# A change to a kernel

A Trainium2 kernel in raw Bass. Each change is traced through the code before it is run; then its result is given, and at the end why.

## The inputs

From the reference program:

~~~python
kernel_name = 'mk_lm_tower_d1_tok_ids1024_r4_c66f20'
~~~

The reference program's inputs, by name, type and shape:

~~~text
x: int32 [8, 512]
L0_tok_weight: float32 [8000, 256]
L0_attn_W_qkv: float32 [768, 256]
L0_attn_W_o: float32 [256, 256]
L0_ffn_gate_w: float32 [8, 256]
L0_ffn_expert_w: float32 [8, 256, 256]
~~~

## The kernel

This version passes the check below. Parts that the changes do not touch are left out, as marked.

~~~python
from contextlib import ExitStack
import numpy as np
import concourse.bass as bass
from concourse import mybir
F32 = mybir.dt.float32
BF16 = mybir.dt.bfloat16
I32 = mybir.dt.int32
U32 = mybir.dt.uint32
ALU = mybir.AluOpType
ACT = mybir.ActivationFunctionType
AX = mybir.AxisListType
P = 128
HEADS = 16
HEAD_DIM = 16
PAIRS = HEAD_DIM // 2
# ... lines 16 to 18 left out
GROUP = 4
TERMS = [(0, 0), (0, 1), (0, 2), (1, 0), (1, 1), (2, 0)]
TROWS = len(TERMS) * HEAD_DIM
MROWS = 3
class Seq:
    def __init__(self, c, q=None):
        self.c, self.q = c, q
        self.index = c if q is None else 2 * q + c
        self.parity = c % 2
    def plus(self, n):
        return Seq(self.c + n, self.q)
class Signal:
    def __init__(self, sem, per, primed=0):
        self.sem, self.per, self.primed = sem, per, primed
    def due(self, s, n):
        return s.q is not None or s.c * self.per + n > 0
    def at(self, s, n):
        value = s.c * self.per + n + self.primed
        assert value > 0, "nothing to wait for, or prime it"
        return value if s.q is None else s.index * self.per + (n + self.primed)
def tower(nc, x, weight, w_qk, w_v, w_o, w_gate, w_exp, rope, ident, identb, mask, tables, out):
    B, S, _ = out.shape
    DEPTH, D = weight.shape
    C = D // P
    T = S // P
    E = w_gate.shape[2]
    G = HEADS // GROUP
# ... lines 46 to 49 left out
    RT = 8
# ... lines 51 to 59 left out
    N1, N2 = len(U1), len(U2)
# ... lines 61 to 65 left out
    YB = (2, 3)
    with ExitStack() as ctx:
        def sb(name, shape, dt=F32):
            return ctx.enter_context(nc.sbuf_tensor(name, shape, dt))
        def signal(name, per, primed=0):
            return Signal(ctx.enter_context(nc.semaphore(name)), per, primed)
        wqk = sb("wqk", [P, C, 4, P])
        wv = sb("wv", [P, C, D])
        wo = sb("wo", [P, C, D])
# ... lines 75 to 77 left out
        idf = sb("idf", [P, P])
# ... lines 79 to 81 left out
        before = sb("before", [P, 2, P], BF16)
# ... lines 83 to 91 left out
        xn = sb("xn", [P, T, D])
        xnT = sb("xnT", [P, C, S])
        turn = sb("turn", [P, 4, S])
        qk = sb("qk", [P, 2, 2, S])
        parts = sb("parts", [P, 3, 2, 2, S], BF16)
        qs = [sb(f"qs{p}", [TROWS + MROWS, HEADS, S], BF16) for p in range(2)]
        ks = [sb(f"ks{p}", [TROWS + MROWS, HEADS, S], BF16) for p in range(2)]
        VN = T * HEADS * 2 * HEAD_DIM
        vbuf = sb("vbuf", [P, max(2 * VN, RT * W)])
        vaug = [vbuf[:, p * VN:(p + 1) * VN].rearrange("p (i h d) -> p i h d", i=T, h=HEADS)
                for p in range(2)]
        negm = sb("negm", [P, 2, T, GROUP])
        mrest = sb("mrest", [P, 2, T, GROUP])
        mparts = sb("mparts", [P, 2, T, MROWS, GROUP], BF16)
# ... lines 106 to 115 stand in the diff
        xr = sb("xr", [P, T, W])
        xn2 = xr[:, :, 0:D]
# ... lines 118 to 123 left out
        tw = turn[0:1, :, 0:NT * E]
        tn = qk[0:1, 0, :, :].rearrange("p a s -> p (a s)")[:, 0:8 * NT].rearrange("p (a n) -> p a n", n=NT)
# ... lines 126 to 132 stand in the diff
        consts = signal("front_consts", 0)
        consts2 = signal("later_consts", 0)
# ... lines 135 to 144 left out
        xt_rdy = signal("xT_ready", C)
        qk_ps = signal("qk_in_psum", 4)
        v_ps = signal("v_in_psum", 2)
        v_rdy = signal("v_ready", 2)
        turned = signal("rope_products", 8)
        roped = signal("rope_sums", 4)
        high = signal("high_parts", 2)
        less = signal("rests", 2)
        middle = signal("middle_parts", 2)
        low = signal("low_parts", 2)
        stacked = signal("stacked", 16 * 4 * len(TERMS))
# ... lines 156 to 159 left out
        mt_ps = signal("maxT_in_psum", G)
        mt_rdy = signal("maxT_ready", G)
        m_in = [signal(f"max_rows_in{p}", 16 * G // 2) for p in range(2)]
        s2_ps = signal("scoresT_in_psum", A2)
        exped = signal("exp_done", A2)
# ... lines 165 to 174 stand in the diff
        xn2_rdy = signal("xn2_ready", T)
        x2_ps = signal("x2T_in_psum", C)
        x2_rdy = signal("x2T_ready", C)
        g_ps = signal("gates_in_psum", 1, 1)
# ... lines 179 to 181 left out
        r_step = signal("route_step", 6, 1)
# ... lines 183 to 191 left out
        y_ps = signal("y_in_psum", RT, 2)
        y_rdy = signal("y_ready", RT, 2)
        y_out = [signal(f"y{u}_scattered", 16) for u in range(RT)]
        waited = signal("waited", 0)
# ... lines 196 to 212 left out
            return probs[:, k % RING, 0:n * w].rearrange("p (h w) -> p h w", w=w)
        def value(sig, rd, n):
# ... lines 215 to 220 stand in the diff
        def tile_no(rd, u):
            return rd[0] * RT + u if rd[1] is None else rd[1] * RT + (rd[0] * RT + u)
        def later_tiles(engine, tile):
# ... lines 224 to 228 left out
        def misc(m):
            return MB + m % 2
        @block.sync
        def _(sp):
            sp.dma_start(ids_all[:, 0:B, :], x).then_inc(ids_in.sem, 16)
            for dst, src in ((idf, ident), (wqk, w_qk), (trig, rope), (wv, w_v)):
                sp.dma_start(dst[:], src).then_inc(consts.sem, 16)
            for dst, src in ((idb, identb), (causal, mask[0]), (rank, mask[1]),
                             (before, tables[0]), (cnt, tables[1]), (tok, tables[2]), (tab, tables[3]), (wg, w_gate)):
# ... lines 238 to 257 stand in the diff
                sp.wait_ge(rows_in.sem, rows_in.at(f, 16 * T))
                sp.dma_start(res[f.parity][:, :, :], emb[f.parity][:, :, :]).then_inc(res_in.sem, 16)
# ... lines 260 to 287 stand in the diff
                    sp.wait_ge(routed.sem, routed.at(b, 16 * T))
                    sp.sem_inc(xr_free.sem, 1)
            schedule(sp, start, body, lambda s: None)
            def load(rd, u):
                row = sp.value_load(tiles[0:1, 0, bass.ds(tile_no(rd, u), 1)], min_val=0, max_val=E * CAP)
                if rd != (0, None):
                    sp.wait_ge(y_out[u].sem, value(y_out[u], rd, 0))
                sp.dma_start(xin[:, u, :], routed_rows[bass.ds(row, P), :]).then_inc(tile_in[u].sem, 16)
            sp.wait_ge(ta_step.sem, N_TA)
# ... lines 297 to 302 stand in the diff
                    sp.dma_start(routed_rows[E * CAP:E * CAP + P, :], pad).then_inc(padded.sem, 16)
                if n == NA - 3:
                    sp.wait_ge(tb_step.sem, 2)
                    for e in range(E // 2):
                        pad_rows(sp, e)
                load((n // RT, None), n % RT)
            sp.wait_ge(routed.sem, B * routed.per)
            sp.wait_ge(padded.sem, 16 * (E + 1))
            sp.wait_ge(tb_step.sem, N_TB)
            later_tiles(sp, load)
            for u in range(RT):
                sp.wait_ge(y_out[u].sem, NT // RT * 16)
        @block.gpsimd
        def _(pool):
# ... lines 317 to 338 left out
            def rope_sum(f, t, eo):
                pool.wait_ge(turned.sem, turned.at(f, 4 * t + eo + 3))
                if t == 0:
                    if low.due(f, 0):
                        pool.wait_ge(low.sem, low.at(f, 0))
                nc.gpsimd.tensor_tensor(qk[:, t, eo, :], turn[:, 2 * eo, :], turn[:, 2 * eo + 1, :],
                                        ALU.add if eo else ALU.subtract).then_inc(roped.sem, 1)
# ... lines 346 to 361 left out
            def base_tile(k, i):
                pool.wait_ge(xn2_rdy.sem, xn2_rdy.at(k, i + 1))
                nc.gpsimd.tensor_tensor(xr[:, i, D:2 * D], h2[:, i, :], xn2[:, i, :],
                                        ALU.add).then_inc(base.sem, 1)
            def route(k, i):
                if i == 0:
                    pool.wait_ge(p_rdy.sem, p_rdy.at(k, 1))
                    pool.wait_ge(base.sem, base.at(k, T))
                    pool.sem_inc(waited.sem, 1)
                nc.gpsimd.indirect_dma_start(
                    out=routed_rows, in_=xr[:, i, :], in_offset=None,
                    out_offset=bass.IndirectOffsetOnAxis(ap=pos[:, 1, i:i + 1].bitcast(U32), axis=0),
                    bounds_check=E * CAP - 1, oob_is_err=False).then_inc(routed.sem, 16)
            def start(s):
                f, n = s.plus(1), s.plus(2)
                for m in (f, n):
# ... lines 378 to 386 stand in the diff
                    mask_unit(s, t // N2, t % N2)
                    if not last:
# ... lines 389 to 392 left out
                            gather(n, t - 1)
                        if t in (6, 7):
# ... lines 395 to 416 stand in the diff
                nc.gpsimd.indirect_dma_start(
                    out=out_rows, in_=y[:, u, :], in_offset=None,
                    out_offset=bass.IndirectOffsetOnAxis(ap=xin[:, u, 2 * D:2 * D + 1].bitcast(U32), axis=0),
                    bounds_check=B * S - 1, oob_is_err=False).then_inc(y_out[u].sem, 16)
# ... lines 421 to 434 left out
        def _(act):
            def copy(dst, src, done):
                nc.scalar.activation(dst, src, ACT.Copy).then_inc(done.sem, 1)
            def xT(n, c):
# ... lines 439 to 452 stand in the diff
                    act.wait_ge(stacked.sem, stacked.at(f, 0))
                copy(parts[:, 0, t, :, :], qk[:, t, :, :], high)
            def middle_part(f, t):
                act.wait_ge(less.sem, less.at(f, t + 1))
                copy(parts[:, 1, t, :, :], qk[:, t, :, :], middle)
            def max_row(s, g, bank):
                act.wait_ge(mt_ps.sem, mt_ps.at(s, g + 1))
                used = m_in[g % 2]
                if used.due(s, 16 * (g // 2)):
                    act.wait_ge(used.sem, used.at(s, 16 * (g // 2)))
                copy(mrow[:, g % 2, :], ps[0:MROWS * GROUP, bank, 0:S // 2].bitcast(BF16), mt_rdy)
            def exp_unit(s, g, k):
# ... lines 465 to 469 left out
                if pv_done.due(s, last_use):
                    act.wait_ge(pv_done.sem, pv_done.at(s, last_use))
                nc.scalar.activation(probs[:, n % RING, 0:w], ps[:, S2B + n % 2, 0:w], ACT.Exp,
# ... lines 473 to 492 stand in the diff
                xT(f, 1)
                act.wait_ge(s_init.sem, N_INIT)
                for t in range(2):
# ... lines 496 to 501 stand in the diff
                xT(n, 0)
                xT(n, 1)
            def body(s, first, last):
                f, n = s.plus(1), s.plus(2)
                for t in range(A2):
                    g, k = t // N2, t % N2
                    exp_unit(s, g, k)
                    if k == 3 and not (first and g == 0):
                        out_T(s if g else s.plus(-1), (g - 1) % G)
                    if k == 5 and g < G - 1:
                        max_row(s, g + 1, misc((2, 8, 13)[g]))
                    if not last:
                        if t == 8:
# ... lines 515 to 535 stand in the diff
                copy(xinT[:, u % 2, :, :].rearrange("p c n -> p (c n)"), ps[:, u % 2, 0:D], xi_rdy)
            def tiles_T(a, b):
                for n in range(a, b):
                    tile_T((n // RT, None), n % RT)
            def end(s):
# ... lines 541 to 551 stand in the diff
                act.wait_ge(tb_step.sem, 2)
                for x_ in range(E // 2):
                    pad_rows(act, E // 2 + x_)
                    tiles_T(13 + x_, 14 + x_)
# ... lines 556 to 559 left out
        def _(dve):
            for p in range(2):
                nc.vector.memset(vaug[p], 1.0).then_inc(s_init.sem, 1)
            for sig in (n_step[1], r_step, h2_rdy, y_rdy):
                dve.sem_inc(sig.sem, sig.primed)
# ... lines 565 to 612 left out
            def products(f, t, x_):
                dve.wait_ge(qk_ps.sem, qk_ps.at(f, 2 * t + x_ + 1))
                if roped.due(f, 2 * t):
                    dve.wait_ge(roped.sem, roped.at(f, 2 * t))
                for eo in range(2):
                    nc.vector.tensor_tensor(turn[:, 2 * eo + x_, :], ps[:, misc(4 * t + x_), :],
                                            trig[:, (eo + x_) % 2, :], ALU.mult).then_inc(turned.sem, 1)
# ... lines 620 to 627 left out
            def split_max(s, g):
                dve.wait_ge(s1_max.sem, s1_max.at(s, (g + 1) * N1))
# ... lines 630 to 634 left out
                nc.vector.tensor_tensor(r, m, q[:, :, 0, :], ALU.subtract).then_inc(m_step.sem, 1)
                dve.wait_ge(m_step.sem, m_step.at(s, 3 * g + 2))
# ... lines 637 to 657 stand in the diff
                dve.wait_ge(res_in.sem, res_in.at(k, 16))
# ... lines 659 to 665 stand in the diff
            def choose(s):
                k = s.plus(-1)
                dve.wait_ge(g_ps.sem, g_ps.at(k, 1))
                sc = ps[:, misc(18), 0:T * E].rearrange("p (i e) -> p i e", e=E)
# ... lines 670 to 683 left out
            def positions(s):
# ... lines 685 to 689 left out
                bank = misc(18)
# ... lines 691 to 697 left out
                nc.vector.tensor_tensor(slot[:, 1, :, :], slot[:, 0, :, :], onehot[:, :, :], ALU.mult)\
                    .then_inc(r_step.sem, 1)
                dve.wait_ge(r_step.sem, r_step.at(k, 5))
                nc.vector.tensor_reduce(pos[:, 0, :], slot[:, 1, :, :], AX.X, ALU.add).then_inc(r_step.sem, 1)
                dve.wait_ge(r_step.sem, r_step.at(k, 6))
# ... lines 703 to 706 left out
            def start(s):
                f, n = s.plus(1), s.plus(2)
                for piece in range(11):
                    front_norm(f, piece)
                dve.wait_ge(consts.sem, 16 * N_CONST)
# ... lines 712 to 717 stand in the diff
                                            ALU.subtract).then_inc(less.sem, 1)
                for t in range(2):
                    dve.wait_ge(middle.sem, middle.at(f, t + 1))
                    nc.vector.tensor_tensor(parts[:, 2, t, :, :], qk[:, t, :, :], parts[:, 1, t, :, :],
                                            ALU.subtract).then_inc(low.sem, 1)
                dve.wait_ge(consts2.sem, 16 * N_CONST2)
# ... lines 724 to 729 left out
            def body(s, first, last):
                f, b, n = s.plus(1), s.plus(-1), s.plus(2)
                for t in range(A1):
                    if not last or t + LEAD < A1:
                        maximum(*ahead(s, t))
                    if t % N1 == 3 and not (last and t // N1 == G - 1):
                        split_max(*ahead(s, t)[0:2])
# ... lines 737 to 761 stand in the diff
            starts = cut(0, E)
            fills = cut(E, 32)
# ... lines 764 to 835 left out
            def tile_sum(rd, u):
                dve.wait_ge(y_ps.sem, value(y_ps, rd, u + 1))
                nc.vector.tensor_tensor(y[:, u, :], ps[:, YB[u % 2], 0:D], xin[:, u, D:2 * D],
                                        ALU.add).then_inc(y_rdy.sem, 1)
            def tile_sums(a, b):
                for n in range(a, b):
                    tile_sum((n // RT, None), n % RT)
# ... lines 843 to 849 stand in the diff
                residual(e, 1)
                for piece in range(11):
                    back_norm(s, piece)
                    if piece in (1, 3, 5, 7, 8, 9):
# ... lines 854 to 862 left out
                tile_sums(14, NA)
            schedule(dve, start, body, end)
# ... lines 865 to 871 stand in the diff
                for i in range(T):
                    mm = pe.transpose(ps[:, bank, i * P:(i + 1) * P], src[:, i, c * P:(c + 1) * P], idf[:, :])
                mm.then_inc(done.sem, 1)
            def turn_xn(n, c):
                pe.wait_ge(xn_rdy.sem, xn_rdy.at(n, T))
                turn_rows(xn, misc(23 + 2 * c), c, xt_ps)
            def project_qk(f, n, c):
                mm = pe.matmul(ps[:, misc((0, 1, 4, 5)[n]), :], wqk[:, c, n, :], xnT[:, c, :],
                               start=(c == 0), stop=(c == C - 1))
                if c == C - 1:
                    mm.then_inc(qk_ps.sem, 1)
            def tokens_by(src, w, bank, tile, done):
                for c in range(C):
                    mm = pe.matmul(ps[:, bank, tile % 2 * D:(tile % 2 + 1) * D], src[:, c, tile * P:(tile + 1) * P],
                                   w[:, c, :], start=(c == 0), stop=(c == C - 1))
                if tile % 2:
                    mm.then_inc(done.sem, 1)
            def turn_max(s, g, bank):
                pe.wait_ge(m_rdy.sem, m_rdy.at(s, g + 1))
                view = ps[0:MROWS * GROUP, bank, 0:S // 2].bitcast(BF16)
                for i in range(T):
# ... lines 893 to 903 stand in the diff
                w = (i + 1) * P
                bank = S1B + at % 3
                if at == 0:
                    pe.wait_ge(stacked.sem, stacked.at(s, stacked.per))
# ... lines 908 to 911 left out
                for x_ in range(n):
# ... lines 913 to 915 left out
                    mm = pe.matmul(ps[:, bank, (x_ + 1) * w - P:(x_ + 1) * w], idb[:, :],
                                   causal[:, :], start=False, stop=True)
                mm.then_inc(s1_ps.sem, 1)
            def pass2_unit(s, g, k):
# ... lines 920 to 926 left out
                for x_ in range(n):
                    hd = g * GROUP + h0 + x_
                    mm = pe.matmul(ps[:, S2B + at % 2, x_ * w:(x_ + 1) * w],
# ... lines 930 to 932 left out
            def pv(s, g, j):
# ... lines 934 to 939 left out
                for k in units:
                    _, h0, nh = U2[k]
                    pr = p_unit(g * N2 + k, U2[k])
                    for x_ in range(nh):
                        hh = h0 + x_
                        mm = pe.matmul(ps[32 * hh:32 * hh + 32, PVB, j * P:S],
                                       vaug[s.parity][:, j, g * GROUP + hh, :], pr[:, x_, :],
                                       start=(j == 0), stop=(j == T - 1))
                    mm.then_inc(pv_done.sem, 1)
            def gates(s):
                k = s.plus(-1)
# ... lines 951 to 957 stand in the diff
                pe.wait_ge(g_step.sem, g_step.at(s.plus(-1), g_step.per))
                for i in range(T + 1):
                    for j in range(min(i + 1, T)):
                        mm = pe.matmul(ps[:, misc(18), (T + i) * E:(T + i + 1) * E],
                                       before[:, 0 if i == j else 1, :], onehot[:, j, :],
                                       start=(j == 0), stop=(j == min(i, T - 1)))
                mm.then_inc(r_ps.sem, 1)
# ... lines 965 to 967 left out
            def start(s):
# ... lines 969 to 972 left out
                pe.wait_ge(xt_rdy.sem, xt_rdy.at(f, C))
# ... lines 974 to 977 left out
                pe.wait_ge(turned.sem, turned.at(f, 2))
                for c in range(C):
                    project_qk(f, 2, c)
                pe.wait_ge(turned.sem, turned.at(f, 4))
                for c in range(C):
                    project_qk(f, 3, c)
                pe.wait_ge(turned.sem, turned.at(f, 6))
# ... lines 985 to 992 stand in the diff
                    pass1_unit(*ahead(s, t))
                    if t == A1 - 5:
                        pe.wait_ge(v_rdy.sem, v_rdy.at(f, 2))
                        turn_max(f, 0, misc(19))
                pe.wait_ge(mt_rdy.sem, mt_rdy.at(f, 1))
                turn_xn(n, 0)
                pe.wait_ge(xt_rdy.sem, xt_rdy.at(n, 1))
                turn_xn(n, 1)
            def body(s, first, last):
                f, b, n = s.plus(1), s.plus(-1), s.plus(2)
                for t in range(A2):
# ... lines 1004 to 1013 left out
                    if t == 0 and not last:
                        if first:
                            pe.wait_ge(v_rdy.sem, v_rdy.at(s, 1))
                        else:
                            pe.wait_ge(r_step.sem, r_step.at(b, 0))
                        pe.wait_ge(xt_rdy.sem, xt_rdy.at(f, 1))
                        project_qk(f, 0, 0)
                    if t == 1 and not last:
                        pe.wait_ge(xt_rdy.sem, xt_rdy.at(f, 2))
                        project_qk(f, 0, 1)
                    if t in (2, 4) and not last:
                        project_qk(f, 1, t // 4)
                    if t == 5:
                        if not last:
                            pe.wait_ge(turned.sem, turned.at(f, 2))
# ... lines 1029 to 1130 stand in the diff
                pe.wait_ge(tile_in[u].sem, value(tile_in[u], rd, 16))
                pe.wait_ge(xi_rdy.sem, value(xi_rdy, rd, u - 1))
                for c in range(C):
                    mm = pe.transpose(ps[:, u % 2, c * P:(c + 1) * P], xin[:, u, c * P:(c + 1) * P], idf[:, :])
                mm.then_inc(xi_ps.sem, 1)
            def expert_tile(rd, u):
# ... lines 1137 to 1139 left out
                for c in range(C):
                    mm = pe.matmul(ps[:, YB[u % 2], 0:D], xinT[:, u % 2, c, :],
                                   we[:, c, bass.ds(e, 1), :].rearrange("p a d -> p (a d)"),
                                   start=(c == 0), stop=(c == C - 1))
                mm.then_inc(y_ps.sem, 1)
# ... lines 1145 to 1148 left out
                    expert_tile((n // RT, None), n % RT)
            def end(s):
# ... lines 1151 to 1169 stand in the diff
                    turn_rows(xn2, misc(16 + c), c, x2_ps)
                expert_tiles(8, 9)
# ... lines 1172 to 1184 left out
def kernel(x, L0_tok_weight, L0_attn_W_qkv, L0_attn_W_o, L0_ffn_gate_w, L0_ffn_expert_w):
# ... lines 1186 to 1188 left out
    D = L0_tok_weight.shape[1]
    B, S = x.shape
    E = L0_ffn_gate_w.shape[0]
    C = D // P
# ... lines 1193 to 1207 left out
    before = np.stack([np.triu(np.ones((P, P)), 1), np.ones((P, P))], axis=1).astype(ml_dtypes.bfloat16)
# ... lines 1209 to 1230 left out
~~~

## The check

Each version is built for the chip and then run in the instruction-level simulator with its race detector on. The run must end, and the outputs must be finite and agree with the reference within bounds. A version can fail by a data race, a semaphore race, a deadlock, NaN or inf, wrong values, a read of memory that it has not written, or a refusal by the build. The simulator fills memory that was never written with NaN and refuses most reads of bytes that still belong to an earlier tile.

## Change 1, to the kernel above

~~~diff
--- before.py
+++ after.py
@@ -106,10 +106,9 @@
         mrow = sb("mrow", [MROWS * GROUP, 2, S], BF16)
         probs = sb("probs", [P, RING, 512])
         oT = sb("oT", [P, 2, S])
-        rden = sb("rden", [P, 2, T * GROUP])
-        attn = sb("attn", [P, T, D])
+        araw = sb("araw", [P, 2, S])
         res = [sb(f"res{p}", [P, T, D]) for p in range(2)]
-        bT = sb("bT", [P, C, S])
+        aT = sb("aT", [P, C, S])
         h2 = sb("h2", [P, T, D])
         gate = sb("gate", [P, 2, T, E])
         gmax = sb("gmax", [P, 2, T])
@@ -126,7 +125,7 @@
         pad = probs[:, 0:2, :].rearrange("p a s -> p (a s)")[:, 0:W]
         y = probs[:, 4:8, :].rearrange("p a (b d) -> p (a b) d", d=D)
         xin = vbuf[:, 0:RT * W].rearrange("p (u w) -> p u w", w=W)
-        xinT = xnT.rearrange("p c s -> p (c s)")[:, 0:2 * D].rearrange("p (u c n) -> p u c n", u=2, c=C)
+        xinT = xn.rearrange("p i d -> p (i d)")[:, 0:2 * D].rearrange("p (u c n) -> p u c n", u=2, c=C)
         ps = ctx.enter_context(nc.psum_tensor("ps", [P, 8, 512], F32))
         NORM_STEPS = 2 * T + 2 + 3 * 3
         ids_in = signal("ids_in", 0)
@@ -165,10 +164,8 @@
         masked = signal("probs_masked", A2)
         pv_done = signal("pv_done", A2)
         ot_rdy = signal("oT_ready", G)
-        o_ps = signal("o_in_psum", G)
-        rd_rdy = signal("denominators", G)
-        at_rdy = signal("attn_ready", G)
-        aT_ps = signal("attnT_in_psum", C, 1)
+        o_in = signal("outputs_moved", 16 * 2 * G)
+        rd_rdy = signal("denominators_inverted", C)
         aT_rdy = signal("attnT_ready", C)
         wo_ps = signal("proj_in_psum", 2)
         h2_rdy = signal("h2_ready", 2, 1)
@@ -215,6 +212,16 @@
             c, r = rd
             base_value = c * sig.per + n + sig.primed
             return base_value if r is None else r * sig.per + base_value
+        def stack(engine, f, part, t):
+            part_rdy = (high, middle, low)[part]
+            engine.wait_ge(part_rdy.sem, part_rdy.at(f, t + 1))
+            dst = (qs, ks)[t][f.parity]
+            for n, term in enumerate(TERMS):
+                if term[t] == part:
+                    for eo in range(2):
+                        r = n * HEAD_DIM + eo * PAIRS
+                        engine.dma_start(dst[r:r + PAIRS, :, :], parts[:, part, t, eo, :])\
+                            .then_inc(stacked.sem, 16)
         def pad_rows(engine, e):
             row = engine.value_load(cnt_i[0:1, e:e + 1], min_val=e * CAP, max_val=(e + 1) * CAP - P)
             engine.dma_start(routed_rows[bass.ds(row, P), :], pad).then_inc(padded.sem, 16)
@@ -238,20 +245,19 @@
                 sp.dma_start(dst[:], src).then_inc(consts2.sem, 16)
             for p in range(2):
                 sp.dma_start(ks[p][TROWS:TROWS + MROWS, :, :], tables[4]).then_inc(consts2.sem, 16)
-            def stack(f, part, t):
-                part_rdy = (high, middle, low)[part]
-                sp.wait_ge(part_rdy.sem, part_rdy.at(f, t + 1))
-                dst = (qs, ks)[t][f.parity]
-                for n, term in enumerate(TERMS):
-                    if term[t] == part:
-                        for eo in range(2):
-                            r = n * HEAD_DIM + eo * PAIRS
-                            sp.dma_start(dst[r:r + PAIRS, :, :], parts[:, part, t, eo, :])\
-                                .then_inc(stacked.sem, 16)
             def max_rows(s, g):
                 sp.wait_ge(mt_rdy.sem, mt_rdy.at(s, g + 1))
                 sp.dma_start(qs[s.parity][TROWS:TROWS + MROWS, g * GROUP:(g + 1) * GROUP, :],
                              mrow[:, g % 2, :]).then_inc(m_in[g % 2].sem, 16)
+            def move_out(s, g):
+                sp.wait_ge(ot_rdy.sem, ot_rdy.at(s, g + 1))
+                used = g // 2
+                if aT_rdy.due(s, used):
+                    sp.sem_inc(waited.sem, 1)
+                    sp.wait_ge(aT_rdy.sem, aT_rdy.at(s, used))
+                half = slice(g % 2 * (P // 2), (g % 2 + 1) * (P // 2))
+                for x_ in range(2):
+                    sp.dma_start(araw[half, x_, :], oT[x_:P:2, g % 2, :]).then_inc(o_in.sem, 16)
             def keep_residual(f, s):
                 if h2_rdy.due(s, 0):
                     sp.wait_ge(h2_rdy.sem, h2_rdy.at(s, 0))
@@ -260,28 +266,32 @@
             def start(s):
                 f = s.plus(1)
                 keep_residual(f, s)
+                sp.dma_start(wo[:], w_o).then_inc(consts2.sem, 16)
                 for part in range(3):
-                    stack(f, part, 0)
-                    stack(f, part, 1)
-                sp.dma_start(wo[:], w_o).then_inc(consts2.sem, 16)
+                    stack(sp, f, part, 0)
                 max_rows(f, 0)
                 sp.dma_start(we[:], w_exp).then_inc(experts_in.sem, 16)
             def body(s, first, last):
                 f, b = s.plus(1), s.plus(-1)
+                if not first:
+                    move_out(b, G - 1)
                 max_rows(s, 1)
                 if not last:
                     if s2_ps.due(s, 0):
                         sp.wait_ge(s2_ps.sem, s2_ps.at(s, 0))
-                    stack(f, 0, 0)
-                    stack(f, 1, 0)
+                    stack(sp, f, 0, 0)
+                    stack(sp, f, 1, 0)
+                move_out(s, 0)
                 max_rows(s, 2)
                 if not last:
-                    stack(f, 0, 1)
-                    stack(f, 2, 0)
-                    stack(f, 1, 1)
-                    stack(f, 2, 1)
+                    stack(sp, f, 0, 1)
+                    stack(sp, f, 2, 0)
+                    stack(sp, f, 1, 1)
+                    stack(sp, f, 2, 1)
                     keep_residual(f, s)
+                move_out(s, 1)
                 max_rows(s, 3)
+                move_out(s, 2)
                 if not last:
                     max_rows(f, 0)
                 if not first:
@@ -297,6 +307,7 @@
             sp.wait_ge(pv_done.sem, (B - 1) * pv_done.per)
             for n in range(NA):
                 if n == VN // W:
+                    move_out(Seq(B - 1), G - 1)
                     sp.wait_ge(pv_done.sem, B * pv_done.per)
                 if n == RT:
                     sp.wait_ge(tb_step.sem, 1)
@@ -378,9 +389,6 @@
                     gather_start(m)
                     for i in range(T):
                         gather(m, i)
-                for t in range(2):
-                    for eo in range(2):
-                        rope_sum(f, t, eo)
             def body(s, first, last):
                 f, b, n = s.plus(1), s.plus(-1), s.plus(2)
                 for t in range(A2):
@@ -395,22 +403,19 @@
                             rope_sum(f, 0, t - 6)
                         if t == 9:
                             rest(f, 0)
-                        if t in (13, 14):
-                            rope_sum(f, 1, t - 13)
-                        if t == 15:
+                        if t in (12, 13):
+                            rope_sum(f, 1, t - 12)
+                        if t == 14:
                             low_part(f, 0)
-                        if t == 17:
+                        if t == 16:
                             rest(f, 1)
-                        if t == 20:
+                        if t == 19:
                             low_part(f, 1)
                     if not first:
-                        if 33 <= t < 33 + T:
-                            base_tile(b, t - 33)
-                        if t in (41, 42):
-                            route(b, t - 41)
-                        if t == 43:
-                            route(b, 2)
-                            route(b, 3)
+                        if 30 <= t < 30 + T:
+                            base_tile(b, t - 30)
+                        if 37 <= t < 37 + T:
+                            route(b, t - 37)
             def scatter(rd, u):
                 pool.wait_ge(y_rdy.sem, value(y_rdy, rd, u + 1))
                 pool.sem_inc(waited.sem, 1)
@@ -439,14 +444,16 @@
                 act.wait_ge(xt_ps.sem, xt_ps.at(n, c + 1))
                 if v_ps.due(n, 0):
                     act.wait_ge(v_ps.sem, v_ps.at(n, 0))
+                if n.c > 1 and g_ps.due(n.plus(-3), 1):
+                    act.wait_ge(g_ps.sem, g_ps.at(n.plus(-3), 1))
                 copy(xnT[:, c, :], ps[:, misc(23 + 2 * c), :], xt_rdy)
             def v_half(s, k):
                 f = s.plus(1)
                 act.wait_ge(v_ps.sem, v_ps.at(f, k + 1))
                 if pv_done.due(s, 0):
                     act.wait_ge(pv_done.sem, pv_done.at(s, 0))
-                copy(vaug[f.parity][:, 2 * k:2 * k + 2, :, 0:HEAD_DIM],
-                     ps[:, misc(12 + 3 * k), :].rearrange("p (i h d) -> p i h d", i=2, d=HEAD_DIM), v_rdy)
+                copy(vaug[f.parity][:, 2 * k:2 * k + 2, :, :].rearrange("p i h (d a) -> p i h d a", a=2)[:, :, :, :, 0],
+                     ps[:, misc(12 - k), :].rearrange("p (i h d) -> p i h d", i=2, d=HEAD_DIM), v_rdy)
             def high_part(f, t):
                 act.wait_ge(roped.sem, roped.at(f, 2 * t + 2))
                 if stacked.due(f, 0):
@@ -473,20 +480,16 @@
                                      scale=HEAD_DIM ** -0.5).then_inc(exped.sem, 1)
             def out_T(s, g):
                 act.wait_ge(pv_done.sem, pv_done.at(s, (g + 1) * N2))
-                if o_ps.due(s, g - 1):
-                    act.wait_ge(o_ps.sem, o_ps.at(s, g - 1))
+                if o_in.due(s, 32 * (g - 1)):
+                    act.wait_ge(o_in.sem, o_in.at(s, 32 * (g - 1)))
                 copy(oT[:, g % 2, :], ps[:, PVB, :], ot_rdy)
-            def attn_T(s, c):
-                k = s.plus(-1)
-                act.wait_ge(aT_ps.sem, aT_ps.at(k, c + 1))
-                if g_ps.due(k, 0):
-                    act.wait_ge(g_ps.sem, g_ps.at(k, 0))
-                copy(bT[:, c, :], ps[:, misc(6 + c), :], aT_rdy)
             def x2_T(s, c):
                 k = s.plus(-1)
                 act.wait_ge(x2_ps.sem, x2_ps.at(k, c + 1))
-                act.wait_ge(wo_ps.sem, wo_ps.at(k, 2))
-                copy(bT[:, c, :], ps[:, misc(16 + c), :], x2_rdy)
+                act.wait_ge(v_ps.sem, v_ps.at(s, 2))
+                if s.c < B - 1:
+                    act.wait_ge(v_ps.sem, v_ps.at(s.plus(1), 2))
+                copy(xnT[:, c, :], ps[:, misc(16 + c), :], x2_rdy)
             def start(s):
                 f, n = s.plus(1), s.plus(2)
                 xT(f, 0)
@@ -496,6 +499,8 @@
                     high_part(f, t)
                 for t in range(2):
                     middle_part(f, t)
+                for part in range(3):
+                    stack(act, f, part, 1)
                 v_half(s, 0)
                 v_half(s, 1)
                 max_row(f, 0, misc(19))
@@ -515,21 +520,19 @@
                             high_part(f, 0)
                         if t == 11:
                             middle_part(f, 0)
-                        if t == 16:
+                        if t == 14:
                             high_part(f, 1)
-                        if t == 19:
+                        if t == 18:
                             middle_part(f, 1)
-                        if t in (26, 31):
-                            v_half(s, t // 31)
+                        if t in (23, 25):
+                            v_half(s, t // 25)
                         if t == 38:
                             max_row(f, 0, misc(19))
-                        if t in (42, 43):
-                            xT(n, t - 42)
+                        if t in (41, 42):
+                            xT(n, t - 41)
                     if not first:
-                        if t in (13, 15):
-                            attn_T(s, t // 15)
-                        if t in (34, 35):
-                            x2_T(s, t - 34)
+                        if t in (29, 31):
+                            x2_T(s, t // 31)
             def tile_T(rd, u):
                 act.wait_ge(xi_ps.sem, value(xi_ps, rd, u + 1))
                 act.wait_ge(y_ps.sem, value(y_ps, rd, u - 1))
@@ -541,11 +544,7 @@
                 e = s.plus(1)
                 act.sem_inc(xi_rdy.sem, xi_rdy.primed)
                 out_T(s, G - 1)
-                tiles_T(0, 1)
-                attn_T(e, 0)
-                attn_T(e, 1)
-                tiles_T(1, 3)
-                tiles_T(3, 9)
+                tiles_T(0, 9)
                 x2_T(e, 0)
                 x2_T(e, 1)
                 tiles_T(9, 13)
@@ -637,21 +636,14 @@
                 nc.vector.tensor_copy(q[:, :, 1, :], r).then_inc(m_step.sem, 1)
                 dve.wait_ge(m_step.sem, m_step.at(s, 3 * g + 3))
                 nc.vector.tensor_tensor(q[:, :, 2, :], r, q[:, :, 1, :], ALU.subtract).then_inc(m_rdy.sem, 1)
-            def divide(s, g, bank):
-                dve.wait_ge(o_ps.sem, o_ps.at(s, g + 1))
-                o = ps[:, bank, :].rearrange("p (n d) -> p n d", d=2 * HEAD_DIM)
-                r = rden[:, g % 2, :]
-                nc.vector.reciprocal(r, o[:, :, HEAD_DIM]).then_inc(rd_rdy.sem, 1)
-                dve.wait_ge(rd_rdy.sem, rd_rdy.at(s, g + 1))
-                if g == 0:
-                    if aT_ps.due(s, 0):
-                        dve.wait_ge(aT_ps.sem, aT_ps.at(s, 0))
-                w = GROUP * HEAD_DIM
-                nc.vector.tensor_tensor(
-                    attn[:, :, g * w:(g + 1) * w].rearrange("p i (h d) -> p i h d", d=HEAD_DIM),
-                    ps[:, bank, :].rearrange("p (i h d) -> p i h d", i=T, d=2 * HEAD_DIM)[:, :, :, 0:HEAD_DIM],
-                    r.rearrange("p (i h a) -> p i h a", i=T, a=1).to_broadcast([P, T, GROUP, HEAD_DIM]),
-                    ALU.mult).then_inc(at_rdy.sem, 1)
+            def divide(s, c):
+                dve.wait_ge(o_in.sem, o_in.at(s, 64 * (c + 1)))
+                if c == 0 and wo_ps.due(s, 0):
+                    dve.wait_ge(wo_ps.sem, wo_ps.at(s, 0))
+                nc.vector.reciprocal(araw[:, 1, :], araw[:, 1, :]).then_inc(rd_rdy.sem, 1)
+                dve.wait_ge(rd_rdy.sem, rd_rdy.at(s, c + 1))
+                nc.vector.tensor_tensor(aT[:, c, :], araw[:, 0, :], araw[:, 1, :], ALU.mult)\
+                    .then_inc(aT_rdy.sem, 1)
             def residual(s, half):
                 k = s.plus(-1)
                 dve.wait_ge(wo_ps.sem, wo_ps.at(k, half + 1))
@@ -659,7 +651,7 @@
                 if base.due(k, 0):
                     dve.wait_ge(base.sem, base.at(k, 0))
                 nc.vector.tensor_tensor(h2[:, 2 * half:2 * half + 2, :], res[k.parity][:, 2 * half:2 * half + 2, :],
-                                        ps[:, misc(10 + half), :].rearrange("p (i d) -> p i d", i=2),
+                                        ps[:, misc(6 + half), :].rearrange("p (i d) -> p i d", i=2),
                                         ALU.add).then_inc(h2_rdy.sem, 1)
             def over(v):
                 return v.unsqueeze(2).to_broadcast([P, T, E])
@@ -712,6 +704,10 @@
                 for t in range(2):
                     products(f, t, 0)
                     products(f, t, 1)
+                    for eo in range(2):
+                        dve.wait_ge(turned.sem, turned.at(f, 4 * t + eo + 3))
+                        nc.vector.tensor_tensor(qk[:, t, eo, :], turn[:, 2 * eo, :], turn[:, 2 * eo + 1, :],
+                                                ALU.add if eo else ALU.subtract).then_inc(roped.sem, 1)
                 for t in range(2):
                     dve.wait_ge(high.sem, high.at(f, t + 1))
                     nc.vector.tensor_tensor(qk[:, t, :, :], qk[:, t, :, :], parts[:, 0, t, :, :],
@@ -737,25 +733,25 @@
                     if not last:
                         if t in (1, 4):
                             products(f, 0, t // 4)
-                        if t in (9, 12):
-                            products(f, 1, t // 12)
-                        for piece in {16: (0,), 17: (1,), 18: (2, 3), 20: (4, 5), 22: (6, 7), 23: (8,),
-                                      33: (9,), 34: (10,)}.get(t, ()):
+                        if t in (8, 11):
+                            products(f, 1, t // 11)
+                        for piece in {10: (0,), 12: (1,), 13: (2, 3), 17: (4, 5), 18: (6, 7), 32: (8,), 33: (9,),
+                                      35: (10,)}.get(t, ()):
                             front_norm(n, piece)
                     if not first:
                         if t == 7:
-                            divide(b, G - 1, misc(3))
-                        if t in (20, 23):
-                            residual(s, t // 23)
-                        for piece in {21: (0,), 22: (1,), 24: (2, 3), 26: (4, 5), 27: (6, 7), 28: (8,), 30: (9,),
-                                      31: (10,)}.get(t, ()):
+                            divide(b, 1)
+                        if t in (14, 19):
+                            residual(s, t // 19)
+                        for piece in {15: (0,), 16: (1,), 20: (2,), 21: (3,), 22: (4, 5), 23: (6, 7), 24: (8,),
+                                      26: (9,), 27: (10,)}.get(t, ()):
                             back_norm(b, piece)
-                        if t == 37:
+                        if t == 34:
                             choose(s)
-                        if t == 39:
+                        if t == 36:
                             positions(s)
-                    if t in (18, 29, 40):
-                        divide(s, t // N1 - 1, misc((9, 14, 21)[t // N1 - 1]))
+                    if t == 29:
+                        divide(s, 0)
             k = [0]
             def cut(at, n):
                 return tab[:, at:at + n]
@@ -843,7 +839,7 @@
             def end(s):
                 e = s.plus(1)
                 first_tiles()
-                divide(s, G - 1, misc(3))
+                divide(s, 1)
                 make_pad()
                 tile_sums(0, 2)
                 residual(e, 0)
@@ -865,7 +861,7 @@
             later_tiles(dve, tile_sum)
         @block.tensor
         def _(pe):
-            for sig in (aT_ps, g_ps, y_ps):
+            for sig in (g_ps, y_ps):
                 pe.sem_inc(sig.sem, sig.primed)
             pe.wait_ge(consts.sem, 16 * N_CONST)
             def turn_rows(src, bank, c, done):
@@ -893,11 +889,6 @@
                     mm = pe.transpose(view[:, i * P:(i + 1) * P],
                                       mparts[:, g % 2, i, :, :].rearrange("p a h -> p (a h)"), idb[:, :])
                 mm.then_inc(mt_ps.sem, 1)
-            def turn_out(s, g, bank):
-                pe.wait_ge(ot_rdy.sem, ot_rdy.at(s, g + 1))
-                for i in range(T):
-                    mm = pe.transpose(ps[:, bank, i * P:(i + 1) * P], oT[:, g % 2, i * P:(i + 1) * P], idf[:, :])
-                mm.then_inc(o_ps.sem, 1)
             def pass1_unit(s, g, k):
                 i, h0, n = U1[k]
                 at = g * N1 + k
@@ -951,7 +942,7 @@
                 pe.wait_ge(x2_rdy.sem, x2_rdy.at(k, C))
                 for i in range(T):
                     for c in range(C):
-                        mm = pe.matmul(ps[:, misc(18), i * E:(i + 1) * E], bT[:, c, i * P:(i + 1) * P],
+                        mm = pe.matmul(ps[:, misc(18), i * E:(i + 1) * E], xnT[:, c, i * P:(i + 1) * P],
                                        wg[:, c, :], start=(c == 0), stop=(c == C - 1))
                 mm.then_inc(g_ps.sem, 1)
             def ranks(s):
@@ -985,8 +976,8 @@
                 tokens_by(xnT, wv, misc(12), 0, v_ps)
                 tokens_by(xnT, wv, misc(12), 1, v_ps)
                 pe.wait_ge(turned.sem, turned.at(f, 8))
-                tokens_by(xnT, wv, misc(15), 2, v_ps)
-                tokens_by(xnT, wv, misc(15), 3, v_ps)
+                tokens_by(xnT, wv, misc(11), 2, v_ps)
+                tokens_by(xnT, wv, misc(11), 3, v_ps)
                 pe.wait_ge(s_init.sem, N_INIT)
                 pe.wait_ge(consts2.sem, 16 * N_CONST2)
                 for t in range(A1 - LEAD, A1):
@@ -1029,102 +1020,70 @@
                         else:
                             pe.wait_ge(r_step.sem, r_step.at(b, 0))
                         turn_max(s, 1, misc(2))
-                    if t == 7 and not first:
-                        if not last:
-                            pe.wait_ge(turned.sem, turned.at(f, 4))
+                    if t in (7, 8) and not last:
+                        pe.wait_ge(mt_rdy.sem, mt_rdy.at(s, 2))
+                        project_qk(f, 2, t - 7)
+                    if t in (9, 11) and not last:
+                        pe.wait_ge(turned.sem, turned.at(f, 4))
+                        project_qk(f, 3, t // 11)
+                    if t in (13, 14) and not first:
+                        pe.wait_ge(aT_rdy.sem, aT_rdy.at(b, C))
+                        if last:
+                            pe.wait_ge(mt_rdy.sem, mt_rdy.at(s, 2))
                         else:
-                            pe.wait_ge(xt_rdy.sem, xt_rdy.at(f, 2))
-                        turn_out(b, G - 1, misc(3))
-                    if t in (8, 9) and not last:
-                        pe.wait_ge(mt_rdy.sem, mt_rdy.at(s, 2))
-                        project_qk(f, 2, t - 8)
-                    if t in (11, 12) and not last:
-                        if first:
-                            pe.wait_ge(turned.sem, turned.at(f, 4))
-                        else:
-                            pe.wait_ge(at_rdy.sem, at_rdy.at(b, G))
-                        project_qk(f, 3, t - 11)
-                    if t == 13 and not first:
-                        pe.wait_ge(at_rdy.sem, at_rdy.at(b, G))
-                        if not last:
                             pe.wait_ge(turned.sem, turned.at(f, 6))
-                        else:
-                            pe.wait_ge(mt_rdy.sem, mt_rdy.at(s, 2))
-                        turn_rows(attn, misc(6), 0, aT_ps)
-                    if t == 15 and not first:
-                        if not last:
-                            pe.wait_ge(turned.sem, turned.at(f, 8))
-                        turn_rows(attn, misc(7), 1, aT_ps)
+                        tokens_by(aT, wo, misc(6), t - 13, wo_ps)
                     if t == 16:
                         if first:
                             pe.wait_ge(turned.sem, turned.at(f, 6))
                         else:
-                            pe.wait_ge(aT_rdy.sem, aT_rdy.at(b, 1))
+                            pe.wait_ge(h2_rdy.sem, h2_rdy.at(b, 1))
                         turn_max(s, 2, misc(8))
-                    if t == 18:
+                    if t in (18, 19) and not first:
+                        if last:
+                            pe.wait_ge(xt_rdy.sem, xt_rdy.at(f, 2))
+                        else:
+                            pe.wait_ge(turned.sem, turned.at(f, 8))
+                        tokens_by(aT, wo, misc(7), t - 16, wo_ps)
+                    if t in (22, 23) and not last:
+                        pe.wait_ge(mt_rdy.sem, mt_rdy.at(s, 3))
+                        tokens_by(xnT, wv, misc(12), t - 22, v_ps)
+                    if t in (24, 25) and not last:
                         if first:
                             pe.wait_ge(turned.sem, turned.at(f, 8))
                         else:
-                            pe.wait_ge(aT_rdy.sem, aT_rdy.at(b, 2))
-                        turn_out(s, 0, misc(9))
-                    if t in (19, 20) and not first:
-                        pe.wait_ge(aT_rdy.sem, aT_rdy.at(b, C))
-                        pe.wait_ge(mt_rdy.sem, mt_rdy.at(s, 3))
-                        tokens_by(bT, wo, misc(10), t - 19, wo_ps)
-                    if t in (22, 23) and not first:
-                        pe.wait_ge(at_rdy.sem, at_rdy.at(s, 1))
-                        tokens_by(bT, wo, misc(11), t - 20, wo_ps)
-                    if t in (25, 26) and not last:
-                        if first:
+                            pe.wait_ge(h2_rdy.sem, h2_rdy.at(b, 2))
+                        tokens_by(xnT, wv, misc(11), t - 22, v_ps)
+                    if t == 27:
+                        if last:
+                            pe.wait_ge(h2_rdy.sem, h2_rdy.at(b, 2))
+                        else:
+                            pe.wait_ge(v_rdy.sem, v_rdy.at(f, 2))
+                        turn_max(s, 3, misc(13))
+                    if t == 29 and not first:
+                        pe.wait_ge(xn2_rdy.sem, xn2_rdy.at(b, T))
+                        if last:
                             pe.wait_ge(mt_rdy.sem, mt_rdy.at(s, 3))
                         else:
-                            pe.wait_ge(h2_rdy.sem, h2_rdy.at(b, 1))
-                        tokens_by(xnT, wv, misc(12), t - 25, v_ps)
-                    if t == 27:
-                        if first:
-                            pe.wait_ge(at_rdy.sem, at_rdy.at(s, 1))
-                        else:
-                            pe.wait_ge(h2_rdy.sem, h2_rdy.at(b, 2))
-                        turn_max(s, 3, misc(13))
-                    if t == 29:
-                        if last:
-                            pe.wait_ge(h2_rdy.sem, h2_rdy.at(b, 1))
-                        else:
                             pe.wait_ge(v_rdy.sem, v_rdy.at(f, 1))
-                        turn_out(s, 1, misc(14))
-                    if t in (30, 31) and not last:
+                        turn_rows(xn2, misc(16), 0, x2_ps)
+                    if t == 31 and not first:
                         pe.wait_ge(mt_rdy.sem, mt_rdy.at(s, 4))
-                        tokens_by(xnT, wv, misc(15), t - 28, v_ps)
-                    if t == 34 and not first:
-                        pe.wait_ge(xn2_rdy.sem, xn2_rdy.at(b, T))
-                        pe.wait_ge(at_rdy.sem, at_rdy.at(s, 2))
-                        turn_rows(xn2, misc(16), 0, x2_ps)
-                    if t == 35 and not first:
-                        if last:
-                            pe.wait_ge(mt_rdy.sem, mt_rdy.at(s, 4))
-                        else:
-                            pe.wait_ge(v_rdy.sem, v_rdy.at(f, 2))
                         turn_rows(xn2, misc(17), 1, x2_ps)
-                    if t == 37 and not first:
+                    if t == 33 and not first:
                         gates(s)
+                    if t == 36 and not first:
+                        ranks(s)
                     if t == 38 and not last:
                         if first:
-                            pe.wait_ge(v_rdy.sem, v_rdy.at(f, 2))
+                            pe.wait_ge(mt_rdy.sem, mt_rdy.at(s, 4))
                         else:
                             pe.wait_ge(x2_rdy.sem, x2_rdy.at(b, 2))
                         turn_max(f, 0, misc(19))
-                    if t == 39 and not first:
-                        ranks(s)
-                    if t == 40:
-                        if not last:
-                            pe.wait_ge(mt_rdy.sem, mt_rdy.at(f, 1))
-                        else:
-                            pe.wait_ge(x2_rdy.sem, x2_rdy.at(b, 2))
-                        turn_out(s, 2, misc(21))
+                    if t == 41 and not last:
+                        pe.wait_ge(mt_rdy.sem, mt_rdy.at(f, 1))
+                        turn_xn(n, 0)
                     if t == 42 and not last:
-                        pe.wait_ge(at_rdy.sem, at_rdy.at(s, 3))
-                        turn_xn(n, 0)
-                    if t == 43 and not last:
                         pe.wait_ge(xt_rdy.sem, xt_rdy.at(n, 1))
                         turn_xn(n, 1)
             def turn_tile(rd, u):
@@ -1151,19 +1110,14 @@
                 e = s.plus(1)
                 pv(s, G - 1, 2)
                 pv(s, G - 1, 3)
-                pe.wait_ge(at_rdy.sem, at_rdy.at(s, 3))
-                turn_out(s, G - 1, misc(3))
                 pe.wait_ge(ta_step.sem, N_TA)
                 pe.wait_ge(experts_in.sem, 16)
                 turn_tile((0, None), 0)
-                pe.wait_ge(at_rdy.sem, at_rdy.at(s, G))
-                pe.wait_ge(r_step.sem, r_step.at(s, 0))
-                turn_rows(attn, misc(6), 0, aT_ps)
-                turn_rows(attn, misc(7), 1, aT_ps)
                 expert_tiles(0, 2)
                 pe.wait_ge(aT_rdy.sem, aT_rdy.at(s, C))
+                pe.wait_ge(r_step.sem, r_step.at(s, 0))
                 for tile in range(T):
-                    tokens_by(bT, wo, misc(10 + tile // 2), tile, wo_ps)
+                    tokens_by(aT, wo, misc(6 + tile // 2), tile, wo_ps)
                 expert_tiles(2, 8)
                 pe.wait_ge(xn2_rdy.sem, xn2_rdy.at(s, T))
                 for c in range(C):
~~~

### Trace

1. Hunks in order.
 - Buffers: `rden`, `attn` and `bT` go; `araw` [P,2,S] and `aT` [P,C,S] come. `xinT` moves from `xnT` to `xn`.
 - Signals: `o_ps`, `at_rdy` and `aT_ps` go. `o_in` (per 16·2·G = 128) comes, and `rd_rdy` now has per C.
 - `stack` takes an engine. SP gains `move_out`. In `start`, the k stacks go to Activation and `wo` loads earlier.
 - Pool: the start rope sums go, and the body slots shift.
 - Activation: `xT` gains a `g_ps` wait, `v_half` writes even columns, `out_T` waits on `o_in`, `attn_T` goes, and `x2_T` writes `xnT` with new `v_ps` waits.
 - DVE: new `divide(s, c)`, `residual` reads misc(6 + half), rope sums in `start`, moved slots.
 - PE: `turn_out` and the attn transposes go, slots and bank waits change, `gates` reads `xnT`, and the output projection reads `aT`.

2. Layout. `vaug` is memset to 1.0, then v fills the even columns of each 32. PV rows 32·hh + 2d therefore hold numerators, and the odd rows hold denominators. `oT[x_:P:2, g % 2, :]` takes 64 rows, landing in `araw` at 64·(g%2) + 16·hh + d. Two groups fill 128 channels for chunk c = g//2, the order `wo[:, c, :]` expects. The exact-row step rule is for compute engines; this operand is a DMA source whose partitions come from dim 0. Values are consistent.

3. Is `araw` overwritten early? Group 2 waits `aT_rdy.at(s, 1)`, which follows `divide(s, 0)`. Group 0 of the next sequence waits `aT_rdy.at(s, 0)` = 2s, after both divides of s−1. In `divide`, the reciprocal is followed by a wait on `rd_rdy.at(s, c + 1)`. `aT` is protected from the projection by `wo_ps.due(s, 0)` and its wait. These close.

4. Can `out_T(s, 2)`'s wait for `o_in` ≥ 32 be met by group 1's increments, since groups 0 and 1 may fly together? It stands at t = 36 (k = 3, g = 3, if N2 is 11). DVE at t = 29 waits for the full 64 before its later maxima. Those maxima appear to feed PE and then Activation, though the `pass1_unit` bank wait is left out. This suspicion is not fully closed by printed lines, but the lookahead points to order. `out_T(s, 3)` waits for 64, and group 2 is issued only after a divide that saw 64. Group 0 of the next sequence wants 96, after `divide(b, 1)` at t = 7 saw 128; PE's `aT_rdy.at(b, C)` wait at t = 13 carries that on.

5. PSUM, where `misc(m)` has only two banks.
 - Even bank in a middle body: turn_max(2); projection 4 after `mt_rdy` 2; wo in 6 after `turned` 6; turn_max(8) after `h2_rdy` 1; v in 12 after `mt_rdy` 3; x2 in 16 after `v_rdy` 1; gates 18 after `x2_rdy`.
 - Odd bank: projection 5 after `turned` 4; wo in 7 after `turned` 8; v in 11 after `h2_rdy` 2; turn_max(13) after `v_rdy` 2; 17 after `mt_rdy` 4; 19 after `x2_rdy` 2; 23 after `mt_rdy.at(f, 1)`; 25 after `xt_rdy.at(n, 1)`.
 Each reuse has a wait for its last reader.

6. `start` rope sums on DVE: the two products precede, and a wait at 4t + eo + 3 stands before each sum. For eo = 1 that is 4t + 4, all four products. `products(f, 1, 0)` waits `roped.at(f, 2)`, already incremented by the same queue. Activation issues its k stacks after its own copies, and `stack` waits on each part. `low_parts` comes from DVE, which does not wait for the stacks there. No cycle.

7. `xnT` now has two tenants. In the body, x2T is written after the v projection of f, read by `gates`, then replaced by `xT(n, c)`. The latter waits `g_ps.at(n.plus(-3), 1)`. For n.c = 2, due gives −1 + 1 = 0, no wait. For n.c = 3 it wants 0 + 1 + 1 = 2: the primed unit plus `gates` of sequence 0. That closes the overwrite.

8. `x2_T` has `act.wait_ge(v_ps.sem, v_ps.at(s, 2))`, unconditional, then a second wait under `if s.c < B - 1`. `v_ps` is `signal("v_in_psum", 2)`, primed 0, so the first value is 2·s.c + 2.
 - Middle body s: 2s + 2, already reached. The second asks 2(s + 1) + 2 = 2s + 4; PE finishes v of f at t = 24, 25, before x2's transpose at 29. Satisfied.
 - Last body, s.c = B − 1: 2B. Second wait skipped.
 - `end`: `e = s.plus(1)`, then `x2_T(e, 0)`. Is s here B − 1? `out_T(s, G - 1)` in the same `end` serves the last sequence, and SP names its partner `move_out(Seq(B - 1), G - 1)`. So e.c = B, and the wait asks 2B + 2.

9. How many increments reach `v_ps`? `tokens_by` increments only when `tile % 2`: two per sequence. The `start` calls project sequence 0 (tiles 1 and 3): 2. Each body that is `not last` projects f through `t in (22, 23)` and `t in (24, 25)`: B − 1 bodies, 2(B − 1). The sum is 2B. `end` calls `tokens_by` with `wo_ps`, not `v_ps`. Could an omitted line add two? `v_half` consumes exactly `v_ps.at(f, k + 1)` for k = 0, 1, so the printed accounting is two per sequence, and no printed line supplies a sequence B. The previous code waited in `x2_T` on `wo_ps.at(k, 2)` with k = e − 1, which `end` does meet; the new wait uses s rather than k.

10. Consequence. Activation finishes `tiles_T(0, 9)`, enters `x2_T(e, 0)`, passes `x2_ps.at(k, 1)` and then waits for 2B + 2 against a maximum of 2B. Nothing later on PE can raise `v_ps`. `gates` waits on `x2_rdy.at(k, C)`, which only this stuck function raises, so routing of the last sequence stops. SP's final wait for `routed.sem` at `B * routed.per` is not met either.

11. Remaining end code. `xinT` over `xn`: the last `turn_xn` reads lie far before, with `xT` copies following them. `move_out` at n = 3 waits for `ot_rdy` from Activation's first end copy, so it is not stuck. PE's `wo` products reuse the misc banks after `r_step.at(s, 0)`. None precedes the stall with a certain fault.

12. Weighing. The possible mix on `o_in` appears ordered through the DVE lookahead, and the PSUM reuses close. The wait for 2B + 2 is certain on every schedule, with only 2B increments available. The forecast is that the run reaches the tail and hangs on Activation.

Verdict before the run: it deadlocks (chance of passing: 3 in 100).

### Result

The version failed with a semaphore race.

~~~text
SemaphoreRace: Activation (I-3265) waits for semaphore $138 outputs_moved >= 928, which can be met by SP (I-360) (incremented it to 912), SP (I-361) (incremented it to 928) and also by SP (I-367) (incremented it to 944), SP (I-368) (incremented it to 960): on hardware the wait may pass after either.
~~~

## Why change 1 failed

Another version passed the same check. Against the failing version:

~~~diff
--- before.py
+++ after.py
@@ -164,7 +164,7 @@
         masked = signal("probs_masked", A2)
         pv_done = signal("pv_done", A2)
         ot_rdy = signal("oT_ready", G)
-        o_in = signal("outputs_moved", 16 * 2 * G)
+        o_in = [signal(f"outputs_moved{p}", 16 * G) for p in range(2)]
         rd_rdy = signal("denominators_inverted", C)
         aT_rdy = signal("attnT_ready", C)
         wo_ps = signal("proj_in_psum", 2)
@@ -257,7 +257,7 @@
                     sp.wait_ge(aT_rdy.sem, aT_rdy.at(s, used))
                 half = slice(g % 2 * (P // 2), (g % 2 + 1) * (P // 2))
                 for x_ in range(2):
-                    sp.dma_start(araw[half, x_, :], oT[x_:P:2, g % 2, :]).then_inc(o_in.sem, 16)
+                    sp.dma_start(araw[half, x_, :], oT[x_:P:2, g % 2, :]).then_inc(o_in[g % 2].sem, 16)
             def keep_residual(f, s):
                 if h2_rdy.due(s, 0):
                     sp.wait_ge(h2_rdy.sem, h2_rdy.at(s, 0))
@@ -480,13 +480,13 @@
                                      scale=HEAD_DIM ** -0.5).then_inc(exped.sem, 1)
             def out_T(s, g):
                 act.wait_ge(pv_done.sem, pv_done.at(s, (g + 1) * N2))
-                if o_in.due(s, 32 * (g - 1)):
-                    act.wait_ge(o_in.sem, o_in.at(s, 32 * (g - 1)))
+                moved = o_in[g % 2]
+                if moved.due(s, 32 * (g // 2)):
+                    act.wait_ge(moved.sem, moved.at(s, 32 * (g // 2)))
                 copy(oT[:, g % 2, :], ps[:, PVB, :], ot_rdy)
             def x2_T(s, c):
                 k = s.plus(-1)
                 act.wait_ge(x2_ps.sem, x2_ps.at(k, c + 1))
-                act.wait_ge(v_ps.sem, v_ps.at(s, 2))
                 if s.c < B - 1:
                     act.wait_ge(v_ps.sem, v_ps.at(s.plus(1), 2))
                 copy(xnT[:, c, :], ps[:, misc(16 + c), :], x2_rdy)
@@ -637,7 +637,8 @@
                 dve.wait_ge(m_step.sem, m_step.at(s, 3 * g + 3))
                 nc.vector.tensor_tensor(q[:, :, 2, :], r, q[:, :, 1, :], ALU.subtract).then_inc(m_rdy.sem, 1)
             def divide(s, c):
-                dve.wait_ge(o_in.sem, o_in.at(s, 64 * (c + 1)))
+                for moved in o_in:
+                    dve.wait_ge(moved.sem, moved.at(s, 32 * (c + 1)))
                 if c == 0 and wo_ps.due(s, 0):
                     dve.wait_ge(wo_ps.sem, wo_ps.at(s, 0))
                 nc.vector.reciprocal(araw[:, 1, :], araw[:, 1, :]).then_inc(rd_rdy.sem, 1)
~~~

The rule comes from the message and the DMA page: at a count short of their total, a semaphore shared by DMAs in flight does not say whose increments filled it. `o_in` counts 128 per sequence. 928 = 7·128 + 32 is `out_T(s, 2)` in sequence 7, `o_in.at(s, 32 * (g - 1))`. It means group 0's two DMAs, which bring the count to 912 and 928. In `move_out(s, 1)`, SP does not wait for group 0's DMAs to complete before it issues group 1's. Group 1's increments, 944 and 960, can therefore be in flight and fill the same count.

`divide(s, 0)` does wait for all 64, but nothing printed carries that to this Activation wait in the last body. That only sequence 7 is named is likely due to DVE's lookahead stopping there.

The repair splits `o_in` by `g % 2`. `out_T(s, 2)` then waits on `o_in[0]`, whose next DMAs, group 2's, can start only after that copy. `divide` waits for both semaphores. This is a cure.

A chip could be harmed: each DMA engine adds its own +1, so group 1's early engines can fill the count while a group 0 engine still reads `oT[:, 0, :]`, and the copy overwrites it. How often is not run.

The trace in hindsight. Step 4 asked the right question about the right wait, then left it with "the lookahead points to order"; step 12 turned that into "appears ordered". It assumed that maxima follow `divide(s, 0)` in every body. The printed `if not last or t + LEAD < A1:` stops them at t = A1 - LEAD in the last one. LEAD's value is left out, so the printed lines do not show whether that is before t = 29, but the last body needed its own trace, and no printed Activation wait before `out_T(s, 2)` established the 64.

Steps 8 to 10 hold on the printed lines: with B = 8, which 928 suggests, `x2_T(e, c)` would want 18 from `v_ps` with 16 increments. That hang was not run, because the race is met first; the passing version removes the `v_ps.at(s, 2)` wait. Step 12's ranking was false: the race is in the body, before `end`, and a detector that considers every order needs no unlucky timing.

To carry over. When alternating buffers share one DMA completion semaphore, check for each intermediate wait whether the other buffer's DMAs may already be in flight, and trace the last iteration separately where lookahead work that might carry the order stops.
